# A change to a kernel

A Trainium2 kernel in raw Bass. Each change is traced through the code before it is run; then its result is given, and at the end why.

## The inputs

The reference program's inputs, by name, type and shape:

~~~text
x: float32 [32, 128, 128]
itok_B_0_2: int32 [32]
itok_B_0_7: int32 [32]
L0_cond_w1_nr: float32 [128, 128]
L0_cond_b1_nr: float32 [128]
L0_cond_w2_nr: float32 [128, 128]
L0_cond_b2_nr: float32 [128]
L0_cond_w1_tsr: float32 [128, 128]
L0_cond_b1_tsr: float32 [128]
L0_cond_w2_tsr: float32 [128, 128]
L0_cond_b2_tsr: float32 [128]
L0_cond_w1_sr: float32 [128, 256]
L0_cond_b1_sr: float32 [256]
L0_cond_w2_sr: float32 [256, 128]
L0_cond_b2_sr: float32 [128]
L0_cond_w3_sr: float32 [128, 128]
L0_cond_b3_sr: float32 [128]
L0_cond_gamma: float32 [128]
L0_cond_beta: float32 [128]
L1_cond_Wi: float32 [8, 128, 512]
L1_cond_bi: float32 [8, 512]
L1_cond_Wo: float32 [8, 512, 128]
L1_cond_bo: float32 [8, 128]
L1_cond_gamma: float32 [8, 128]
L1_cond_beta: float32 [8, 128]
~~~

## The kernel

This version passes the check below.

~~~python
from contextlib import ExitStack
import concourse.bass as bass
from concourse import mybir
P = 128
G = 4
ALU = mybir.AluOpType
ACT = mybir.ActivationFunctionType
F32 = mybir.dt.float32
F32R = mybir.dt.float32r
I32 = mybir.dt.int32
EPS0 = 1e-5
EPS1 = 1e-12
def conditional_then_expert_layers(nc, x, indices, w0, rows0, cols0_dram, wi, wo, b_hid_dram, rows1, out):
    N, S, H = x.shape
    _, E, I = wi.shape
    NG = N // G
    KI = I // P
    BR = 4
    NR, TSR, SR = range(3)
    AHEAD = 3
    assert S == P and H == P and I == 4 * P and NG % 2 == 0 and NG >= 6
    assert w0.shape == (H, 9 * H) and rows0.shape == (5 * H,) and rows1.shape == (3 * E * H,)
    with ExitStack() as ctx:
        def sb(name, shape, dt=F32):
            return ctx.enter_context(nc.sbuf_tensor(name, shape, dt))
        def psum(name, shape):
            return ctx.enter_context(nc.psum_tensor(name, shape, F32))
        def sem(name):
            return ctx.enter_context(nc.semaphore(name))
        ident = sb("ident", [P, P])
        raw_idx = sb("raw_idx", [P, 2, N], I32)
        idx_tmp = sb("idx_tmp", [1, 2, N], I32)
        is_sr = sb("is_sr", [P, N + G], I32)
        sr_mask = sb("sr_mask", [P, G], I32)
        branch = sb("branch", [1, N + 2 * G], I32)
        expert_of = sb("expert_of", [1, N], I32)
        x_in = sb("x_in", [P, 2, G, H])
        tok = sb("tok", [P, N, H])
        n_tok = sb("n_tok", [P, 2, G, H])
        x1T = sb("x1T", [P, G + N, S])
        w_in = sb("w_in", [P, 4, H])
        w_first = sb("w_first", [P, 2, G, H])
        w_last = sb("w_last", [P, BR, H])
        w_mid = sb("w_mid", [P, 2, H])
        gb0_row = sb("gb0_row", [P, 2, H])
        cols0 = sb("cols0", [P, 7])
        SR_HI, MID, GAMMA, BETA = range(3, 7)
        b_last = sb("b_last", [P, BR, H])
        wi_sb = sb("wi_sb", [P, E, I])
        wo_sb = sb("wo_sb", [P, E, KI, H])
        b_hid = sb("b_hid", [P, E, KI])
        w_hid = sb("w_hid", [P, 4, I])
        bo_row = sb("bo_row", [P, E, H])
        g1_row = sb("g1_row", [P, E, H])
        be1_row = sb("be1_row", [P, E, H])
        xT = sb("xT", [P, G, S])
        h_lo = sb("h_lo", [P, 2, G, S])
        h_hi = sb("h_hi", [P, G, S])
        h_sr = sb("h_sr", [P, G, S])
        hidT = sb("hidT", [P, 2, KI, S])
        stats0 = sb("stats0", [P, G, 6])
        mv0 = sb("mv0", [P, 2, G, 2])
        var0 = sb("var0", [P, 2, G])
        rstd0 = sb("rstd0", [P, 2, G])
        stats1 = sb("stats1", [P, 2, 6])
        mv1 = sb("mv1", [P, 2, 2, 2])
        var1 = sb("var1", [P, 2, 2])
        rstd1 = sb("rstd1", [P, 2, 2])
        eps0 = sb("eps0", [P, G])
        eps1 = sb("eps1", [P, 2])
        gelu_fetched = sb("gelu_fetched", [P, 1])
        minus_half = sb("minus_half", [P, G])
        p_xT = psum("p_xT", [P, G, S])
        p_hT = [psum(f"p_hT{k}", [P, G, S]) for k in range(2)]
        p_mid = psum("p_mid", [P, G, S])
        p_last = psum("p_last", [P, G, H])
        p_x1T = psum("p_x1T", [P, G, S])
        p_hid = [psum(f"p_hid{k}", [P, I]) for k in range(2)]
        p_out = (p_mid, p_xT)
        idx_loaded = sem("idx_loaded")
        x_loaded = [sem(f"x_loaded{k}") for k in range(2)]
        tok_start_loaded = sem("tok_start_loaded")
        tok_rest_loaded = sem("tok_rest_loaded")
        w_in_loaded = sem("w_in_loaded")
        cols0_loaded = sem("cols0_loaded")
        b_last_loaded = sem("b_last_loaded")
        b_hid_loaded = sem("b_hid_loaded")
        w0_loaded = sem("w0_loaded")
        wi_loaded = sem("wi_loaded")
        wo_loaded = sem("wo_loaded")
        bo_loaded = sem("bo_loaded")
        rows_loaded = sem("rows_loaded")
        zeroed = sem("zeroed")
        ident_made = sem("ident_made")
        idx_step = sem("idx_step")
        idx_ready = sem("idx_ready")
        psum_cleared = sem("psum_cleared")
        xT_done = sem("xT_done")
        xT_copied = sem("xT_copied")
        w_first_ready = sem("w_first_ready")
        lo_done = sem("lo_done")
        hi_done = sem("hi_done")
        h_ready = sem("h_ready")
        mid_done = sem("mid_done")
        sr_ready = sem("sr_ready")
        mask_ready = sem("mask_ready")
        selected = sem("selected")
        last_done = sem("last_done")
        xb_ready = sem("xb_ready")
        y_ready = sem("y_ready")
        stats0_ready = sem("stats0_ready")
        mv0_ready = sem("mv0_ready")
        var0_ready = sem("var0_ready")
        rstd0_ready = sem("rstd0_ready")
        n_ready = sem("n_ready")
        residual_ready = sem("residual_ready")
        x1T_done = sem("x1T_done")
        x1T_copied = sem("x1T_copied")
        bo_ready = sem("bo_ready")
        biased = sem("biased")
        w_hid_ready = sem("w_hid_ready")
        hid_done = sem("hid_done")
        hidT_ready = sem("hidT_ready")
        o_done = sem("o_done")
        r_ready = sem("r_ready")
        stats1_ready = sem("stats1_ready")
        mv1_ready = sem("mv1_ready")
        var1_ready = sem("var1_ready")
        rstd1_ready = sem("rstd1_ready")
        centred = sem("centred")
        y1_ready = sem("y1_ready")
        stored = sem("stored")
        sp_passed = sem("sp_passed")
        dve_passed = sem("dve_passed")
        x_dram = x.rearrange("(g j) s h -> g s j h", j=G)
        out_dram = out.rearrange("(g j) s h -> g s j h", j=G)
        def wait_alone(eng, s, value, passed):
            eng.wait_ge(s, value)
            eng.sem_inc(passed, 1)
        def group(t, g):
            return t[:, bass.ds(g * G, G), :]
        registers = {}
        def load_values(eng, name, src, first, count, top):
            for k in range(count):
                if f"{name}{k}" not in registers:
                    registers[f"{name}{k}"] = eng.alloc_register(f"{name}{k}")
            regs = [registers[f"{name}{k}"] for k in range(count)]
            eng.load(regs, src[0:1, bass.ds(first, count)])
            return regs, lambda k: eng.snap(regs[k], min_val=0, max_val=top)
        block = ctx.enter_context(nc.Block())
        def row(ap, first, n, parts=P):
            return ap[first:first + n].rearrange("(a n) -> a n", a=1).broadcast_to([parts, n])
        def flat(t):
            return t.rearrange("p a h -> p (a h)")
        W0 = 3 * 16
        ROWS = 2 * 16
        ZEROED = 6
        FIRST, LAST = 3, NG - 2
        @block.sync
        def _(sp):
            def load_x(g, par):
                if g > 1:
                    sp.wait_ge(xT_done, g - 1)
                sp.dma_start(x_in[:, par], x_dram[g]).then_inc(x_loaded[par], 16)
            def token_major(first, count):
                return x[first * G:(first + count) * G].rearrange("n s h -> s n h")
            load_x(0, 0)
            sp.dma_start(flat(w_in[:]), w0[:, 0:4 * H]).then_inc(w_in_loaded, 16)
            load_x(1, 1)
            sp.dma_start(flat(w_mid[:]), w0[:, 7 * H:9 * H]).then_inc(w0_loaded, 16)
            sp.dma_start(flat(b_last[:, 0:3, :]), row(rows0, 0, 3 * H)).then_inc(b_last_loaded, 16)
            sp.dma_start(flat(w_last[:, 0:3, :]), w0[:, 4 * H:7 * H]).then_inc(w0_loaded, 16)
            sp.dma_start(tok[:, 0:2 * G, :], token_major(0, 2)).then_inc(tok_start_loaded, 16)
            sp.dma_start(flat(gb0_row[:]), row(rows0, 3 * H, 2 * H)).then_inc(w0_loaded, 16)
            sp.dma_start(b_hid[:], b_hid_dram).then_inc(b_hid_loaded, 16)
            load_x(2, 0)
            load_x(3, 1)
            sp.dma_start(tok[:, 2 * G:N, :], token_major(2, NG - 2)).then_inc(tok_rest_loaded, 16)
            sp.dma_start(flat(bo_row[:]), row(rows1, 0, E * H)).then_inc(bo_loaded, 16)
            load_x(4, 0)
            load_x(5, 1)
            sp.dma_start(wi_sb[:], wi).then_inc(wi_loaded, 16)
            for g in range(6, NG):
                load_x(g, g % 2)
            sp.dma_start(wo_sb[:], wo).then_inc(wo_loaded, 16)
            for k, t in enumerate((g1_row, be1_row)):
                sp.dma_start(flat(t[:]), row(rows1, (k + 1) * E * H, E * H)).then_inc(rows_loaded, 16)
            with sp.Fori(0, NG - 1) as g:
                wait_alone(sp, y1_ready, g * G + G, sp_passed)
                sp.dma_start(out_dram[bass.ds(g, 1)].rearrange("a s j h -> (a s) j h"),
                             group(tok, g)).then_inc(stored, 16)
            for first in (N - G, N - G + 2):
                sp.wait_ge(y1_ready, first + 2)
                sp.dma_start(out[first:first + 2].rearrange("n s h -> s n h"), tok[:, first:first + 2, :]).then_inc(stored, 16)
            sp.wait_ge(stored, 16 * (NG + 1))
        @block.gpsimd
        def _(pool):
            nc.gpsimd.memset(ident[:], 0.0).then_inc(zeroed, 1)
            pool.wait_ge(zeroed, 1)
            nc.gpsimd.affine_select(out=ident[:], in_=ident[:], compare_op=ALU.not_equal, fill=1.0, base=0,
                                    pattern=[[-1, P]], channel_multiplier=1).then_inc(ident_made, 1)
            nc.gpsimd.memset(b_last[:, 3, :], 0.0).then_inc(zeroed, 1)
            nc.gpsimd.memset(w_last[:, 3, :], 0.0).then_inc(zeroed, 1)
            nc.gpsimd.memset(minus_half[:], -0.5).then_inc(zeroed, 1)
            nc.gpsimd.memset(eps0[:], EPS0).then_inc(zeroed, 1)
            nc.gpsimd.memset(eps1[:], EPS1).then_inc(zeroed, 1)
            nc.gpsimd.memset(n_tok[:, 1], 0.0).then_inc(n_ready, G)
            pool.wait_ge(zeroed, ZEROED)
            def add_last_bias(g):
                _, br = load_values(pool, "pool_br", branch, g * G, G, BR - 1)
                for j in range(G):
                    at = tok[:, bass.ds(g * G + j, 1), :]
                    nc.gpsimd.tensor_tensor(out=at, in0=at, in1=b_last[:, bass.ds(br(j), 1), :], op=ALU.add).then_inc(xb_ready, 1)
            def invert_deviation0(g, par):
                pool.wait_ge(mv0_ready, g * G + G)
                nc.gpsimd.tensor_tensor(out=var0[:, par, :], in0=mv0[:, par, :, 1], in1=eps0[:], op=ALU.add).then_inc(var0_ready, 1)
                pool.wait_ge(var0_ready, g + 1)
                nc.gpsimd.tensor_tensor(out=rstd0[:, par, :], in0=var0[:, par, :], in1=minus_half[:], op=ALU.pow).then_inc(rstd0_ready, 1)
            def residual(g, par):
                pool.wait_ge(n_ready, g * G + 2 * G)
                nc.gpsimd.tensor_tensor(out=group(tok, g), in0=n_tok[:, par],
                                        in1=gb0_row[:, 0:1, :].broadcast_to([P, G, H]), op=ALU.mult).then_inc(residual_ready, 1)
            def add_bo(i, e):
                nc.gpsimd.tensor_tensor(out=tok[:, bass.ds(i, 1), :], in0=tok[:, bass.ds(i, 1), :],
                                        in1=bo_row[:, bass.ds(e, 1), :], op=ALU.add).then_inc(biased, 1)
            def invert_deviation1(u, par):
                if not isinstance(u, int) or u > 1:
                    pool.wait_ge(y1_ready, 2 * u - 2)
                pool.wait_ge(mv1_ready, 2 * u + 2)
                nc.gpsimd.tensor_tensor(out=var1[:, par, :], in0=mv1[:, par, :, 1], in1=eps1[:], op=ALU.add).then_inc(var1_ready, 1)
                pool.wait_ge(var1_ready, u + 1)
                nc.gpsimd.tensor_tensor(out=rstd1[:, par, :], in0=var1[:, par, :], in1=minus_half[:, 0:2], op=ALU.pow).then_inc(rstd1_ready, 1)
            def step(g, par):
                if not isinstance(g, int) or g < NG - 1:
                    add_last_bias(g + 1)
                invert_deviation0(g, par)
                residual(g - 1, 1 - par)
            pool.wait_ge(idx_ready, 1)
            pool.wait_ge(b_last_loaded, 16)
            pool.wait_ge(tok_start_loaded, 16)
            add_last_bias(0)
            add_last_bias(1)
            pool.wait_ge(tok_rest_loaded, 16)
            invert_deviation0(0, 0)
            pool.wait_ge(w0_loaded, W0)
            step(1, 1)
            pool.wait_ge(bo_loaded, 16)
            nc.gpsimd.tensor_tensor(out=bo_row[:], in0=bo_row[:], in1=gb0_row[:, 1:2, :].broadcast_to([P, E, H]),
                                    op=ALU.add).then_inc(bo_ready, 1)
            step(2, 0)
            with pool.Fori(FIRST, LAST, 2) as g:
                step(g, 1)
                step(g + 1, 0)
            pool.wait_ge(residual_ready, 2)
            pool.wait_ge(bo_ready, 1)
            def group_step(q, first=False):
                _, ex = load_values(pool, "pool_ex", expert_of, q * G, G, E - 1)
                for j in range(G):
                    add_bo(q * G + j, ex(j))
                    if j % 2 == 1 and not first:
                        invert_deviation1(2 * q - 4 + j // 2, j // 2)
            group_step(0, True)
            step(NG - 1, 1)
            residual(NG - 1, 1)
            group_step(1, True)
            group_step(2)
            pool.wait_ge(residual_ready, NG)
            with pool.Fori(3, NG) as q:
                group_step(q)
            for u in range(2 * NG - 4, 2 * NG):
                invert_deviation1(u, u % 2)
        @block.tensor
        def _(pe):
            def transpose_x(g, par):
                pe.wait_ge(x_loaded[par], 8 * (g - par) + 16)
                for j in range(G):
                    mm = nc.tensor.transpose(p_xT[:, j, :], x_in[:, par, j, :], ident[:])
                mm.then_inc(xT_done, 1)
            def transpose_n(g, par):
                pe.wait_ge(n_ready, g * G + 2 * G)
                if isinstance(g, int) and g >= NG - 4:
                    pe.wait_ge(x1T_copied, g + 1)
                for j in range(G):
                    mm = nc.tensor.transpose(p_x1T[:, j, :], n_tok[:, par, j, :], ident[:])
                mm.then_inc(x1T_done, 1)
            def load_branches(g, par):
                return load_values(pe, f"pe_br{par}_", branch, g * G, G, BR - 1)
            def first_product(g, par, after_mid=True):
                pe.wait_ge(w_first_ready, g * G + G)
                pe.wait_ge(xT_copied, g + 1)
                for j in range(G):
                    mm = nc.tensor.matmul(p_hT[0][:, j, :], w_first[:, par, j, :], xT[:, j, :], start=True, stop=True)
                    if j == 0 and after_mid:
                        mm.then_inc(mid_done, 1)
                mm.then_inc(lo_done, 1)
                nc.tensor.matmul(flat(p_hT[1][:]), w_in[:, 3, :], flat(xT[:]), start=True, stop=True).then_inc(hi_done, 1)
            def mid_product(g, par, c):
                for j in range(G):
                    with pe.If_eq(c[j], SR):
                        pe.wait_ge(h_ready, (G + 1) * (g + 1))
                        nc.tensor.matmul(p_mid[:, j, :], w_mid[:, 0, :], h_lo[:, par, j, :], start=True, stop=False)
                        nc.tensor.matmul(p_mid[:, j, :], w_mid[:, 1, :], h_hi[:, j, :], start=False, stop=True)
            def last_product(g, par, c):
                pe.wait_ge(selected, g + 1)
                for j in range(G):
                    slot = bass.ds(pe.snap(c[j], min_val=0, max_val=BR - 1), 1)
                    mm = nc.tensor.matmul(p_last[:, j, :], h_lo[:, par, j, :], flat(w_last[:, slot, :]), start=True, stop=True)
                mm.then_inc(last_done, 1)
            def step(g, par, transpose_back=True):
                before = branches[1 - par]
                mid_product(g - 1, 1 - par, before)
                first_product(g, par)
                if not isinstance(g, int) or g < NG - 1:
                    transpose_x(g + 1, 1 - par)
                load_branches(g, par)
                if transpose_back:
                    transpose_n(g - 4, par)
                last_product(g - 1, 1 - par, before)
            def keep_warm(count):
                for _ in range(count):
                    nc.tensor.transpose(p_x1T[:, 0, :], ident[:], ident[:])
            pe.wait_ge(ident_made, 1)
            keep_warm(9)
            transpose_x(0, 0)
            keep_warm(7)
            pe.wait_ge(w_in_loaded, 16)
            first_product(0, 0, after_mid=False)
            transpose_x(1, 1)
            pe.wait_ge(idx_ready, 1)
            branches = [load_branches(g, g)[0] for g in range(2)]
            pe.wait_ge(w0_loaded, W0)
            pe.wait_ge(psum_cleared, 1)
            pe.wait_ge(zeroed, ZEROED)
            step(1, 1, False)
            step(2, 0, False)
            with pe.Fori(FIRST, LAST, 2) as g:
                step(g, 1)
                step(g + 1, 0)
            step(NG - 1, 1)
            def hidden(i, slot, par, after_mid=False):
                pe.wait_ge(w_hid_ready, i + 1)
                for k in range(KI):
                    cols = slice(k * P, (k + 1) * P)
                    mm = nc.tensor.matmul(p_hid[par][:, cols], w_hid[:, slot, cols], flat(x1T[:, bass.ds(G + i, 1), :]),
                                          start=True, stop=True)
                    if k == 0 and after_mid:
                        mm.then_inc(mid_done, 1)
                mm.then_inc(hid_done, 1)
            def output(i, j, e):
                for k in range(KI):
                    if k % 2 == 0:
                        pe.wait_ge(hidT_ready, KI * i + k + 2)
                    mm = nc.tensor.matmul(p_out[j // 2][:, j % 2, :], hidT[:, j % 2, k, :],
                                          wo_sb[:, bass.ds(e, 1), k, :].rearrange("p a h -> p (a h)"),
                                          start=(k == 0), stop=(k == KI - 1))
                mm.then_inc(o_done, 1)
            mid_product(NG - 1, 1, branches[1])
            hidden(0, 0, 0, after_mid=True)
            hidden(1, 1, 1)
            transpose_n(NG - 4, 0)
            last_product(NG - 1, 1, branches[1])
            _, e0 = load_values(pe, "pe_e0_", expert_of, 0, G - 1, E - 1)
            pe.wait_ge(wo_loaded, 16)
            def group_step(q, first=False, last=False):
                for j in range(G):
                    i = q * G + j
                    if j == G - 1 and not first and not last:
                        pe.wait_ge(x1T_copied, NG + 1)
                    if j < G - 1 + (not last) and not (first and j == 0):
                        hidden(i + 1, (j + 1) % 4, (j + 1) % 2)
                    if first and j > 0:
                        transpose_n(NG - G + j, j % 2)
                    if j % 2 == 0 and not first:
                        pe.wait_ge(r_ready, 2 * q + j // 2 - 1)
                    if j == G - 1:
                        load_values(pe, "pe_ex", expert_of, i, 1 if last else G, E - 1)
                    output(i, j, e0(j) if first and j < G - 1 else pe.snap(registers[f"pe_ex{(j + 1) % G}"], min_val=0, max_val=E - 1))
            group_step(0, first=True)
            with pe.Fori(1, NG - 1) as q:
                group_step(q)
            group_step(NG - 1, last=True)
        @block.scalar
        def _(act):
            act.dma_start(flat(raw_idx[:]), indices.rearrange("(a b) n -> a (b n)", a=1).broadcast_to([P, 2 * N])).then_inc(idx_loaded, 16)
            act.dma_start(cols0[:], cols0_dram).then_inc(cols0_loaded, 16)
            act.wait_ge(zeroed, ZEROED)
            nc.scalar.activation(gelu_fetched[:], eps0[:, 0:1], ACT.Gelu)
            def copy_xT(g):
                act.wait_ge(xT_done, g + 1)
                nc.scalar.copy(xT[:], p_xT[:]).then_inc(xT_copied, 1)
            def gelu_in(g, par):
                _, br = load_values(act, "act_br", branch, g * G, G, BR - 1)
                act.wait_ge(lo_done, g + 1)
                for j in range(G):
                    nc.scalar.activation(h_lo[:, par, j:j + 1, :], p_hT[0][:, j:j + 1, :], ACT.Gelu,
                                         bias=cols0[:, bass.ds(br(j), 1)]).then_inc(h_ready, 1)
                act.wait_ge(hi_done, g + 1)
                nc.scalar.activation(h_hi[:], p_hT[1][:], ACT.Gelu, bias=cols0[:, SR_HI:SR_HI + 1]).then_inc(h_ready, 1)
            def gelu_mid(g):
                act.wait_ge(mid_done, g + 1)
                nc.scalar.activation(h_sr[:], p_mid[:], ACT.Gelu, bias=cols0[:, MID:MID + 1]).then_inc(sr_ready, 1)
            def copy_x1T(g):
                act.wait_ge(x1T_done, g + 2)
                nc.scalar.activation(group(x1T, g + 1), p_x1T[:], ACT.Identity, bias=cols0[:, BETA:BETA + 1],
                                     scale=cols0[:, GAMMA:GAMMA + 1]).then_inc(x1T_copied, 1)
            def step(g, par, transpose_back=True):
                gelu_mid(g - 1)
                gelu_in(g, par)
                if transpose_back:
                    copy_x1T(g - 4)
                copy_xT(g + 1)
            copy_xT(0)
            act.wait_ge(idx_ready, 1)
            act.wait_ge(cols0_loaded, 16)
            gelu_in(0, 0)
            copy_xT(1)
            step(1, 1, False)
            step(2, 0, False)
            with act.Fori(FIRST, LAST, 2) as g:
                step(g, 1)
                step(g + 1, 0)
            _, ex = load_values(act, "act_e0_", expert_of, 0, G, E - 1)
            def place_w_hid(i):
                nc.scalar.copy(w_hid[:, i:i + 1, :], wi_sb[:, bass.ds(ex(i), 1), :]).then_inc(w_hid_ready, 1)
            gelu_mid(NG - 2)
            gelu_in(NG - 1, 1)
            act.wait_ge(wi_loaded, 16)
            place_w_hid(0)
            place_w_hid(1)
            copy_x1T(NG - 5)
            gelu_mid(NG - 1)
            place_w_hid(2)
            place_w_hid(3)
            act.wait_ge(b_hid_loaded, 16)
            def gelu_hidden(i, par, e):
                act.wait_ge(hid_done, i + 1)
                for k in range(KI):
                    nc.scalar.activation(hidT[:, par, k, :], p_hid[par][:, k * P:(k + 1) * P], ACT.Gelu,
                                         bias=b_hid[:, bass.ds(e, 1), k]).then_inc(hidT_ready, 1)
            def group_step(q, first=False):
                _, ex = load_values(act, "act_ex", expert_of, q * G, G, E - 1)
                for j in range(G):
                    gelu_hidden(q * G + j, j % 2, ex(j))
                    if first:
                        copy_x1T(NG - G + j)
            group_step(0, first=True)
            with act.Fori(1, NG) as q:
                group_step(q)
        @block.vector
        def _(dve):
            dve.wait_ge(idx_loaded, 16)
            nc.vector.tensor_scalar(idx_tmp[:, 0, :], raw_idx[0:1, 0, :], 0, 8, ALU.is_lt, ALU.mult).then_inc(idx_step, 1)
            nc.vector.tensor_scalar(idx_tmp[:, 1, :], raw_idx[0:1, 1, :], 0, E, ALU.is_lt, ALU.mult).then_inc(idx_step, 1)
            nc.vector.tensor_scalar(branch[:, 0:N], raw_idx[0:1, 0, :], 0, 3, ALU.max, ALU.min).then_inc(idx_step, 1)
            dve.wait_ge(idx_step, 3)
            nc.vector.tensor_tensor(branch[:, 0:N], branch[:, 0:N], idx_tmp[:, 0, :], ALU.add).then_inc(idx_step, 1)
            nc.vector.tensor_tensor(expert_of[:], raw_idx[0:1, 1, :], idx_tmp[:, 1, :], ALU.add).then_inc(idx_step, 1)
            nc.vector.memset(branch[:, N:N + 2 * G], 0).then_inc(idx_step, 1)
            dve.wait_ge(idx_step, 6)
            nc.vector.tensor_scalar(branch[:, 0:N], branch[:, 0:N], 3, None, ALU.min).then_inc(idx_step, 1)
            nc.vector.tensor_scalar(expert_of[:], expert_of[:], 0, E - 1, ALU.max, ALU.min).then_inc(idx_step, 1)
            dve.wait_ge(idx_step, 8)
            nc.vector.nop().then_inc(idx_ready, 1)
            def place_w_first(g, par):
                _, br = load_values(dve, "dve_br", branch, g * G, G, BR - 1)
                for j in range(G):
                    nc.vector.tensor_copy(w_first[:, par, j:j + 1, :], w_in[:, bass.ds(br(j), 1), :]).then_inc(w_first_ready, 1)
            dve.wait_ge(w_in_loaded, 16)
            place_w_first(0, 0)
            nc.vector.memset(p_mid[:], 0.0).then_inc(psum_cleared, 1)
            place_w_first(1, 1)
            nc.vector.tensor_scalar(is_sr[:, 0:N], raw_idx[:, 0, :], SR, None, ALU.is_equal).then_inc(idx_step, 1)
            nc.vector.memset(is_sr[:, N:N + G], 0).then_inc(idx_step, 1)
            dve.wait_ge(idx_step, 10)
            def select(g, par):
                wait_alone(dve, sr_ready, g + 1, dve_passed)
                nc.vector.copy_predicated(h_lo[:, par], sr_mask[:, :, None].broadcast_to([P, G, S]), h_sr[:]).then_inc(selected, 1)
            def set_mask(g):
                if not isinstance(g, int) or g > 0:
                    dve.wait_ge(selected, g)
                nc.vector.tensor_copy(sr_mask[:], is_sr[:, bass.ds(g * G, G)]).then_inc(mask_ready, 1)
            def norm0(g, par):
                dve.wait_ge(rstd0_ready, g + 1)
                for j in range(G):
                    nc.vector.tensor_scalar(n_tok[:, par, j:j + 1, :], tok[:, bass.ds(g * G + j, 1), :],
                                            mv0[:, par, j, 0:1], rstd0[:, par, j:j + 1],
                                            ALU.subtract, ALU.mult).then_inc(n_ready, 1)
            def step(g, par):
                dve.wait_ge(last_done, g + 1)
                dve.wait_ge(xb_ready, g * G + G)
                nc.vector.tensor_tensor(group(tok, g), p_last[:], group(tok, g), ALU.add).then_inc(y_ready, 1)
                wait_alone(dve, y_ready, g + 1, dve_passed)
                for j in range(G):
                    nc.vector.bn_stats(stats0[:, j, :], flat(tok[:, bass.ds(g * G + j, 1), :])).then_inc(stats0_ready, 1)
                if not isinstance(g, int) or g < NG - 1:
                    dve.wait_ge(mask_ready, g + 2)
                    select(g + 1, 1 - par)
                wait_alone(dve, stats0_ready, g * G + G, dve_passed)
                for j in range(G):
                    nc.vector.bn_aggr(mv0[:, par, j, :], stats0[:, j, :]).then_inc(mv0_ready, 1)
                if not isinstance(g, int) or g > 0:
                    norm0(g - 1, 1 - par)
                if not isinstance(g, int) or g < NG - 2:
                    set_mask(g + 2)
                if not isinstance(g, int) or g + 3 < NG:
                    place_w_first(g + 3, 1 - par)
            def place_w_hid(i, slot, e):
                if not isinstance(i, int) or i > 3:
                    dve.wait_ge(hid_done, i - 3)
                nc.vector.tensor_copy(w_hid[:, slot:slot + 1, :], wi_sb[:, bass.ds(e, 1), :]).then_inc(w_hid_ready, 1)
            dve.wait_ge(lo_done, 1)
            place_w_first(2, 0)
            set_mask(0)
            dve.wait_ge(mask_ready, 1)
            select(0, 0)
            set_mask(1)
            for g in range(FIRST):
                step(g, g % 2)
            with dve.Fori(FIRST, LAST, 2) as g:
                step(g, 1)
                step(g + 1, 0)
            step(NG - 1, 1)
            def pair_step(u, par, before=None, then=()):
                pair = tok[:, bass.ds(u * 2, 2), :]
                dve.wait_ge(o_done, 2 * u + 2)
                dve.wait_ge(biased, 2 * u + 2)
                nc.vector.tensor_tensor(pair, p_out[par][:, 0:2, :], pair, ALU.add).then_inc(r_ready, 1)
                if before is not None:
                    dve.wait_ge(mv1_ready, 2 * u)
                    centre(u - 1, 1 - par, before)
                for args in then[0:1]:
                    place_w_hid(*args)
                wait_alone(dve, r_ready, u + 1, dve_passed)
                for j in range(2):
                    nc.vector.bn_stats(stats1[:, j, :], flat(tok[:, bass.ds(2 * u + j, 1), :])).then_inc(stats1_ready, 1)
                for args in then[1:2]:
                    place_w_hid(*args)
                wait_alone(dve, stats1_ready, 2 * u + 2, dve_passed)
                for j in range(2):
                    nc.vector.bn_aggr(mv1[:, par, j, :], stats1[:, j, :]).then_inc(mv1_ready, 1)
                if before is not None:
                    scale(u - 1, 1 - par, before)
            def centre(u, par, e):
                for j in range(2):
                    rj = tok[:, bass.ds(2 * u + j, 1), :]
                    nc.vector.scalar_tensor_tensor(out=rj, in0=rj, scalar=mv1[:, par, j, 0:1],
                                                   in1=g1_row[:, bass.ds(e[j], 1), :],
                                                   op0=ALU.subtract, op1=ALU.mult).then_inc(centred, 1)
            def scale(u, par, e):
                dve.wait_ge(rstd1_ready, u + 1)
                dve.wait_ge(centred, 2 * u + 2)
                for j in range(2):
                    rj = tok[:, bass.ds(2 * u + j, 1), :]
                    nc.vector.scalar_tensor_tensor(out=rj, in0=rj, scalar=rstd1[:, par, j:j + 1],
                                                   in1=be1_row[:, bass.ds(e[j], 1), :],
                                                   op0=ALU.mult, op1=ALU.add).then_inc(y1_ready, 1)
            _, ex = load_values(dve, "dve_ex", expert_of, G, G - 1, E - 1)
            dve.wait_ge(w_hid_ready, G)
            dve.wait_ge(wi_loaded, 16)
            place_w_hid(4, 0, ex(0))
            dve.wait_ge(x1T_done, NG - 1)
            norm0(NG - 1, 1)
            dve.wait_ge(rows_loaded, ROWS)
            pair_step(0, 0, then=((5, 1, ex(1)), (6, 2, ex(2))))
            def group_step(q, last=False):
                n = G + AHEAD + (1 if last else G)
                _, ex = load_values(dve, "dve_ex", expert_of, q * G - G, n, E - 1)
                e = {k - G: ex(k) for k in range(n) if last or k < G or k >= G + AHEAD}
                first = q * G + AHEAD
                pair_step(2 * q - 1, 1, before=(e[-4], e[-3]),
                          then=((first, 3, e[3]),) if last else ((first, 3, e[3]), (first + 1, 0, e[4])))
                pair_step(2 * q, 0, before=(e[-2], e[-1]),
                          then=() if last else ((first + 2, 1, e[5]), (first + 3, 2, e[6])))
                return [e[j] for j in range(G)] if last else None
            with dve.Fori(1, NG - 1) as q:
                group_step(q)
            e = group_step(NG - 1, last=True)
            dve.wait_ge(mv1_ready, N - 2)
            centre(2 * NG - 2, 0, e[0:2])
            pair_step(2 * NG - 1, 1)
            scale(2 * NG - 2, 0, e[0:2])
            dve.wait_ge(mv1_ready, N)
            centre(2 * NG - 1, 1, e[2:4])
            scale(2 * NG - 1, 1, e[2:4])
def kernel(**inputs):
    import numpy as _np
    import concourse.bacc as _bacc
    from concourse import mybir as _mybir
    from concourse.bass_utils import run_bass_kernel_spmd as _run
    a0 = {k[len("L0_cond_"):]: _np.asarray(v) for k, v in inputs.items() if k.startswith("L0_cond_")}
    a1 = {k[len("L1_cond_"):]: _np.asarray(v) for k, v in inputs.items() if k.startswith("L1_cond_")}
    h = a0["w1_nr"].shape[0]
    laid_out = {
        "x": _np.asarray(inputs["x"]),
        "indices": _np.stack([_np.asarray(inputs["itok_B_0_2"]), _np.asarray(inputs["itok_B_0_7"])]),
        "w0": _np.concatenate([a0["w1_nr"], a0["w1_tsr"], a0["w1_sr"], a0["w2_nr"], a0["w2_tsr"], a0["w3_sr"],
                               a0["w2_sr"][:h], a0["w2_sr"][h:]], axis=1),
        "rows0": _np.concatenate([a0["b2_nr"], a0["b2_tsr"], a0["b3_sr"], a0["gamma"], a0["beta"]]),
        "cols0": _np.stack([a0["b1_nr"], a0["b1_tsr"], a0["b1_sr"][:h], a0["b1_sr"][h:], a0["b2_sr"],
                            a0["gamma"], a0["beta"]], axis=1),
        "wi": a1["Wi"].transpose(1, 0, 2),
        "wo": a1["Wo"].reshape(a1["Wo"].shape[0], -1, h, h).transpose(2, 0, 1, 3),
        "b_hid": a1["bi"].reshape(-1, a1["bi"].shape[1] // h, h).transpose(2, 0, 1),
        "rows1": _np.concatenate([a1["bo"].ravel(), a1["gamma"].ravel(), a1["beta"].ravel()]),
    }
    nc = _bacc.Bacc("TRN2", target_bir_lowering=False, num_devices=1)
    arrays, args = {}, []
    for name, a in laid_out.items():
        a = _np.ascontiguousarray(a)
        arrays[f"in_{name}_dram"] = a
        args.append(nc.dram_tensor(f"in_{name}_dram", a.shape, _mybir.dt.from_np(a.dtype), kind="ExternalInput").ap())
    args.append(nc.dram_tensor("out_0_dram", laid_out["x"].shape, _mybir.dt.float32, kind="ExternalOutput").ap())
    conditional_then_expert_layers(nc, *args)
    r = _run(nc, [arrays], core_ids=[0])
    return r.results[0]["out_0_dram"]
~~~

## The check

Each version is built for the chip and then run in the instruction-level simulator with its race detector on. The run must end, and the outputs must be finite and agree with the reference within bounds. A version can fail by a data race, a semaphore race, a deadlock, NaN or inf, wrong values, a read of memory that it has not written, or a refusal by the build. The simulator fills memory that was never written with NaN and refuses most reads of bytes that still belong to an earlier tile.

## Change 1, to the kernel above

~~~diff
--- before.py
+++ after.py
@@ -77,6 +77,7 @@
         p_x1T = psum("p_x1T", [P, G, S])
         p_hid = [psum(f"p_hid{k}", [P, I]) for k in range(2)]
         p_out = (p_mid, p_xT)
+        p_out_last = p_last
         idx_loaded = sem("idx_loaded")
         x_loaded = [sem(f"x_loaded{k}") for k in range(2)]
         tok_start_loaded = sem("tok_start_loaded")
@@ -101,7 +102,7 @@
         lo_done = sem("lo_done")
         hi_done = sem("hi_done")
         h_ready = sem("h_ready")
-        mid_done = sem("mid_done")
+        last_mid_done = sem("last_mid_done")
         sr_ready = sem("sr_ready")
         mask_ready = sem("mask_ready")
         selected = sem("selected")
@@ -285,14 +286,15 @@
                 mm.then_inc(x1T_done, 1)
             def load_branches(g, par):
                 return load_values(pe, f"pe_br{par}_", branch, g * G, G, BR - 1)
-            def first_product(g, par, after_mid=True):
-                pe.wait_ge(w_first_ready, g * G + G)
+            def first_product(g, par):
+                if not isinstance(g, int) or g > 0:
+                    pe.wait_ge(w_first_ready, g * G + G)
                 pe.wait_ge(xT_copied, g + 1)
                 for j in range(G):
+                    if isinstance(g, int) and g == 0:
+                        pe.wait_ge(w_first_ready, j + 1)
                     mm = nc.tensor.matmul(p_hT[0][:, j, :], w_first[:, par, j, :], xT[:, j, :], start=True, stop=True)
-                    if j == 0 and after_mid:
-                        mm.then_inc(mid_done, 1)
-                mm.then_inc(lo_done, 1)
+                    mm.then_inc(lo_done, 1)
                 nc.tensor.matmul(flat(p_hT[1][:]), w_in[:, 3, :], flat(xT[:]), start=True, stop=True).then_inc(hi_done, 1)
             def mid_product(g, par, c):
                 for j in range(G):
@@ -324,7 +326,7 @@
             transpose_x(0, 0)
             keep_warm(7)
             pe.wait_ge(w_in_loaded, 16)
-            first_product(0, 0, after_mid=False)
+            first_product(0, 0)
             transpose_x(1, 1)
             pe.wait_ge(idx_ready, 1)
             branches = [load_branches(g, g)[0] for g in range(2)]
@@ -344,13 +346,14 @@
                     mm = nc.tensor.matmul(p_hid[par][:, cols], w_hid[:, slot, cols], flat(x1T[:, bass.ds(G + i, 1), :]),
                                           start=True, stop=True)
                     if k == 0 and after_mid:
-                        mm.then_inc(mid_done, 1)
+                        mm.then_inc(last_mid_done, 1)
                 mm.then_inc(hid_done, 1)
-            def output(i, j, e):
+            def output(i, j, e, last=False):
+                out_at = p_out_last[:, 0, :] if last else p_out[j // 2][:, j % 2, :]
                 for k in range(KI):
                     if k % 2 == 0:
                         pe.wait_ge(hidT_ready, KI * i + k + 2)
-                    mm = nc.tensor.matmul(p_out[j // 2][:, j % 2, :], hidT[:, j % 2, k, :],
+                    mm = nc.tensor.matmul(out_at, hidT[:, j % 2, k, :],
                                           wo_sb[:, bass.ds(e, 1), k, :].rearrange("p a h -> p (a h)"),
                                           start=(k == 0), stop=(k == KI - 1))
                 mm.then_inc(o_done, 1)
@@ -374,7 +377,8 @@
                         pe.wait_ge(r_ready, 2 * q + j // 2 - 1)
                     if j == G - 1:
                         load_values(pe, "pe_ex", expert_of, i, 1 if last else G, E - 1)
-                    output(i, j, e0(j) if first and j < G - 1 else pe.snap(registers[f"pe_ex{(j + 1) % G}"], min_val=0, max_val=E - 1))
+                    output(i, j, e0(j) if first and j < G - 1 else pe.snap(registers[f"pe_ex{(j + 1) % G}"], min_val=0, max_val=E - 1),
+                           last=last and j == G - 1)
             group_step(0, first=True)
             with pe.Fori(1, NG - 1) as q:
                 group_step(q)
@@ -390,14 +394,17 @@
                 nc.scalar.copy(xT[:], p_xT[:]).then_inc(xT_copied, 1)
             def gelu_in(g, par):
                 _, br = load_values(act, "act_br", branch, g * G, G, BR - 1)
-                act.wait_ge(lo_done, g + 1)
+                act.wait_ge(lo_done, g * G + G)
                 for j in range(G):
                     nc.scalar.activation(h_lo[:, par, j:j + 1, :], p_hT[0][:, j:j + 1, :], ACT.Gelu,
                                          bias=cols0[:, bass.ds(br(j), 1)]).then_inc(h_ready, 1)
                 act.wait_ge(hi_done, g + 1)
                 nc.scalar.activation(h_hi[:], p_hT[1][:], ACT.Gelu, bias=cols0[:, SR_HI:SR_HI + 1]).then_inc(h_ready, 1)
             def gelu_mid(g):
-                act.wait_ge(mid_done, g + 1)
+                if isinstance(g, int) and g == NG - 1:
+                    act.wait_ge(last_mid_done, 1)
+                else:
+                    act.wait_ge(lo_done, g * G + G + 1)
                 nc.scalar.activation(h_sr[:], p_mid[:], ACT.Gelu, bias=cols0[:, MID:MID + 1]).then_inc(sr_ready, 1)
             def copy_x1T(g):
                 act.wait_ge(x1T_done, g + 2)
@@ -508,7 +515,7 @@
                 if not isinstance(i, int) or i > 3:
                     dve.wait_ge(hid_done, i - 3)
                 nc.vector.tensor_copy(w_hid[:, slot:slot + 1, :], wi_sb[:, bass.ds(e, 1), :]).then_inc(w_hid_ready, 1)
-            dve.wait_ge(lo_done, 1)
+            dve.wait_ge(lo_done, G)
             place_w_first(2, 0)
             set_mask(0)
             dve.wait_ge(mask_ready, 1)
@@ -575,9 +582,21 @@
             with dve.Fori(1, NG - 1) as q:
                 group_step(q)
             e = group_step(NG - 1, last=True)
+            def add_last(i, src):
+                dve.wait_ge(o_done, i + 1)
+                dve.wait_ge(biased, i + 1)
+                nc.vector.tensor_tensor(tok[:, i, :], src, tok[:, i, :], ALU.add).then_inc(r_ready, 1)
+            dve.wait_ge(r_ready, 2 * NG - 1)
+            add_last(N - 2, p_out[1][:, 0, :])
             dve.wait_ge(mv1_ready, N - 2)
             centre(2 * NG - 2, 0, e[0:2])
-            pair_step(2 * NG - 1, 1)
+            add_last(N - 1, p_out_last[:, 0, :])
+            for j in range(2):
+                dve.wait_ge(r_ready, 2 * NG + j)
+                nc.vector.bn_stats(stats1[:, j, :], tok[:, N - 2 + j, :]).then_inc(stats1_ready, 1)
+            dve.wait_ge(stats1_ready, N)
+            for j in range(2):
+                nc.vector.bn_aggr(mv1[:, 1, j, :], stats1[:, j, :]).then_inc(mv1_ready, 1)
             scale(2 * NG - 2, 0, e[0:2])
             dve.wait_ge(mv1_ready, N)
             centre(2 * NG - 1, 1, e[2:4])
~~~

### Trace

1. The diff, in order.
 - `p_out_last = p_last`: a second name for an existing PSUM tensor, no new bank.
 - `mid_done` is replaced by `last_mid_done`.
 - `first_product`: group 0 waits `w_first_ready` per token, and each of the four matmuls increments `lo_done`. The `mid_done` increment and `after_mid` parameter go.
 - `hidden` increments `last_mid_done`. `output` gets `last`, which writes `p_out_last[:, 0, :]`.
 - `gelu_in` waits `lo_done >= g*G+G`. `gelu_mid` waits `lo_done >= g*G+G+1`, or `last_mid_done >= 1` for NG-1.
 - The DVE prologue waits `lo_done >= G`.
 - The last pair on DVE is split: two `add_last`, two `bn_stats`, two `bn_aggr` replace `pair_step(2 * NG - 1, 1)`.

2. Names. `mid_done` was used in `first_product`, `hidden` and `gelu_mid`; all three are edited. `lo_done` was waited on in `gelu_in` and before `place_w_first(2, 0)`; both are rescaled. The only `after_mid=False` caller is edited. `after_mid` remains a parameter of `hidden`. No stale name is left.

3. Group 0 start. PE waits `w_first_ready` 1, 2, 3, 4 before tokens 0..3. DVE increments once after each copy of `w_first[:, 0, j]`, in queue order, so value j+1 covers slice j. The matmul for token 0 may run while DVE writes slice 1; the bytes are disjoint. `place_w_first(1, 1)` writes the other half. Overwriting half 0 by `place_w_first(2, 0)` waits `lo_done >= 4`, which is the fourth matmul of group 0. With the old constant 1 this would have been a race; 4 closes it. Groups 1 onward still wait g*4+4.

4. `lo_done` counts. After group g the value is 4(g+1). `gelu_in(0)` waits 4, `gelu_in(1)` waits 8, `gelu_in(g)` in the loop 4g+4, `gelu_in(NG-1)` 4NG. Each is the last matmul of its group, so `p_hT[0]` is not read while PE writes it. Could the next group's write into `p_hT[0]` meet the ACT read? `first_product(g)` waits `xT_copied >= g+1`, and `copy_xT(g)` follows `gelu_in(g-1)` on the strict FIFO ACT queue. This order does not use the changed semaphores.

5. `gelu_mid`. For g=0 the wait is 5, the first matmul of group 1. On PE, `step(1)` issues `mid_product(0)` and then `first_product(1)`; the Trainium skill, in "TensorE: Matmul & The Clock Gate", states that MATMULs start and complete in program order. Value 5 therefore covers all writes to `p_mid` for group 0, and can come from no earlier matmul because group 0 gives exactly 4. In the middle, g=4: wait 21, first matmul of group 5. For g=NG-2: wait 4NG-3, first matmul of group NG-1. For g=NG-1 there is no group NG, and `hidden(0, 0, 0, after_mid=True)` supplies the single `last_mid_done`. `isinstance(g, int)` is false in the loop, where g-1 never reaches NG-1 anyway.

6. Can the new wait deadlock? `first_product(1)` needs `w_first_ready` 8 and `xT_copied` 2. ACT does `gelu_in(0)`, `copy_xT(1)` and only then `gelu_mid(0)`. `copy_xT(1)` needs `transpose_x(1, 1)`, issued before. The dependency is the same matmul that formerly raised `mid_done`, so no cycle is added.

7. `p_mid` and `h_sr` reuse. `mid_product(g)` waits `h_ready >= 5(g+1)`, reached after `gelu_mid(g-1)` on ACT. `gelu_mid(g)` overwrites `h_sr` after the matmul that follows `last_product(g-1)`, which waited `selected >= g`. Both chains survive.

8. Last output. `output(N-1)` writes `p_last[:, 0, :]`, [P,128] fp32 within one 2 KiB bank. Earlier accesses are `last_product(NG-1)` on PE and the DVE read in `step(NG-1)`. For j=2 of the last group PE waits `r_ready >= 2NG-2`, an increment that DVE makes long after that read. k=0 has start=True, so stale data and bits in the bank do not matter. The increment on the k=3 matmul still gives `o_done` = N.

9. Bank conflict in the split. `add_last(N - 2, p_out[1][:, 0, :])` reads the `p_xT` bank at `o_done >= N-1`, while PE may be running `output(N-1)`. Under the old target that would share a bank and quadrant. Now PE writes `p_last`; ACT at that time reads only `p_hid`. `hidden(N-1)` was issued before `output(N-2)`. The read of `p_last` waits `o_done >= N`. In addition, j=2's write of `p_xT` waits for pairs up to 2NG-3, the last earlier user of that bank. The collision does not occur.

10. `add_last` operands. Output [P,128] in SBUF, one PSUM input and one SBUF input, all fp32, all starting at partition 0: legal for VectorE. `biased >= N-1` and `>= N` cover Pool's `add_bo` on tokens N-2 and N-1. Pool places `invert_deviation1(2NG-6)` between these adds; it needs `mv1_ready` 4NG-10 and `y1_ready` 4NG-14, and DVE has 4NG-2 and 4NG-4. No hang.

11. `r_ready` counts. Pairs 0..2NG-2 give 2NG-1, which the added wait meets. The two adds give 2NG and 2NG+1. `bn_stats` for j=0 waits 2NG and for j=1 waits 2NG+1, so each reads a finished row. The highest PE wait is 2NG-2, unaffected by the additional increment.

12. Statistics. Before the new `bn_stats`, `mv1_ready >= N-2` shows that the previous aggregates have finished reading `stats1`. `stats1_ready` reaches 2*2NG = N, as waited. Is `mv1[:, 1]` free? Its readers for pair 2NG-3 are `centre`, covered by the `centred` wait in `scale`, and Pool, covered by `rstd1_ready >= 2NG-2` there. `scale(2NG-3)` ran within the last `group_step`. The dropped `wait_alone` increments of `dve_passed` have no waiter.

13. End. Pool's last inversion needs `mv1_ready` 4NG and `y1_ready` 4NG-4, both available before `scale(2NG-1)`. `scale(2NG-2)` needs `rstd1_ready` 2NG-1, from aggregates already issued. `y1_ready` still reaches N in token order for the two final stores.

14. Forecast: no fault is found. The riskiest new access is the DVE read of `p_out[1][:, 0, :]` during the last output; `out_at = p_out_last[:, 0, :] if last` moves PE to another bank and closes it. The version should pass.

Verdict before the run: it passes the check (chance of passing: 92 in 100).

### Result

The version passed the check.

## Why change 1 passed

A near version failed with a data race:

~~~text
PsumBankConflict: PSUM bank conflict (core 0): Activation READ(p_hT0) and the earlier PE WRITE(p_hT0) both use PSUM bank 1, partitions 0-31, and nothing orders them: the earlier instruction is PE instruction #24 and engine Activation is only synchronized with PE instructions through #21.
Prior Instruction I-781 :  PE Matmult wait:S[w_first_ready]>=4 out=[dt.float32@p_hT0_set+384:[[512, 128], [1, 128]]] in=[dt.float32@xT_set+384:[[512, 128], [1, 128]], dt.float32@w_first_set+384:[[1024, 128], [1, 128]]] start_tensor_calc=True stop_tensor_calc=True tile_size=(128, 128) tile_position=(0, 0)  update:S[lo_done]++1
[cut]
~~~

From that version to this one:

~~~diff
--- before.py
+++ after.py
@@ -395,9 +395,6 @@
             def gelu_in(g, par):
                 _, br = load_values(act, "act_br", branch, g * G, G, BR - 1)
-                if not isinstance(g, int):
-                    act.wait_ge(lo_done, g * G + G)
-                for j in range(G):
-                    if isinstance(g, int):
-                        act.wait_ge(lo_done, g * G + j + 1)
+                act.wait_ge(lo_done, g * G + G)
+                for j in range(G):
                     nc.scalar.activation(h_lo[:, par, j:j + 1, :], p_hT[0][:, j:j + 1, :], ACT.Gelu,
                                          bias=cols0[:, bass.ds(br(j), 1)]).then_inc(h_ready, 1)
~~~

The easiest place to break this is the finer `lo_done` count. `first_product` now increments it after every matmul, but the four token slices of `p_hT[0]` share one PSUM bank. `gelu_in` waits `act.wait_ge(lo_done, g * G + G)`, the fourth matmul of its group, before its first read.

The near version waited `g * G + j + 1` when `g` was an int, so in group 0 token 0's activation could start at 1. Its message names a PE write at `p_hT0_set+384`, the token 3 slice, as PE instruction #24, with Activation synchronized only through #21. #21 is three earlier, likely the token 0 matmul. Slices of different tokens are disjoint bytes, yet the message puts the read and the write in bank 1, partitions 0-31, with nothing ordering them. The deciding rule is in the message and in the Trainium skill's PSUM page: order two engines by bank and quadrant, not by address. The wait for 4 orders the whole group.

The tail follows the same rule. `add_last(N - 2, p_out[1][:, 0, :])` may read while PE computes the last output, but `out_at` sends that output to `p_out_last`, another tensor in another bank. Its read waits `o_done` N. The simulator pass does not settle the chip; not run there.

The trace in hindsight. The forecast was right. Step 4 decided it: each `gelu_in` waits for the last matmul of its group, 4 for group 0 and 4NG for group NG-1. Step 9 closed the matching bank risk in the tail.

Step 10 is false where it says "Pool places `invert_deviation1(2NG-6)` between these adds". In Pool's last `group_step` that inversion follows the add for token N-3 and precedes the add for N-2. No inversion lies between the adds for N-2 and N-1; the one after N-1 is 2NG-5. The waits it gives, 4NG-10 and 4NG-14, are right for 2NG-6, and the absence of a hang stands.

The pass agrees with the counts in steps 5, 11 and 12. No step rested on left-out lines.

To carry over. When a semaphore is changed to count each matmul instead of each group, check that every reader on another engine still waits for the last matmul into that PSUM bank, even if it reads only a slice that is already finished.
